# A change to a kernel

A Trainium2 kernel in Tile for eight cores. Each change is traced through the code before it is run; then its result is given, and at the end why.

## The inputs

From the reference program:

~~~python
kernel_name = 'mk_xattn_ffn_d1_seqx_r4_293de5'
~~~

The reference program's inputs, by name, type and shape, before any split over the cores:

~~~text
x: bfloat16 [2, 512, 512]
ctx_2048: bfloat16 [2, 1024, 512]
L0_xattn_Wq: bfloat16 [512, 512]
L0_xattn_bq: bfloat16 [512]
L0_xattn_Wkv: bfloat16 [512, 1024]
L0_xattn_bkv: bfloat16 [1024]
L0_xattn_Wp: bfloat16 [512, 512]
L0_xattn_bp: bfloat16 [512]
L0_ffn_Wg: bfloat16 [8, 512, 512]
L0_ffn_Wu: bfloat16 [8, 512, 512]
L0_ffn_Wd: bfloat16 [8, 512, 512]
L0_ffn_Wr: bfloat16 [512, 8]
L0_ffn_temperature: bfloat16 [1]
~~~

## The kernel

This version passes the check below.

~~~python
import numpy as np
import concourse.bass as bass
import concourse.tile as tile
from concourse import mybir
F32 = mybir.dt.float32
F16 = mybir.dt.float16
BF = mybir.dt.bfloat16
ACT = mybir.ActivationFunctionType
OP = mybir.AluOpType
AX = mybir.AxisListType
RG = [list(range(8))]
H, HD, D = 16, 32, 512
MAGIC = 12582912.0
LN255 = float(np.log(255.0))
QSCALE = float(1.0 / np.sqrt(np.float32(HD)))
CENTER = float(1.0 / np.e)
LOWER = float(np.float32(0.5 - np.log(4.0 / 3.0)))
UPPER = 0.5
L255H = float(np.float16(LN255))
L255L = LN255 - L255H
def input_shard_spec():
    return {
        "L0_ffn_Wg": ("hbm", None, None),
        "L0_ffn_Wu": ("hbm", None, None),
        "L0_ffn_Wd": ("hbm", None, None),
    }
def kernel(tc, ins, outs):
    nc = tc.nc
    V, G, A, T, S = nc.vector, nc.gpsimd, nc.scalar, nc.tensor, nc.sync
    x = ins["x"][:].flatten_outer_dims()
    ctx = ins["ctx_2048"][:].flatten_outer_dims()
    out = outs[0][:].flatten_outer_dims()
    E = mybir.EngineType
    from contextlib import ExitStack
    with ExitStack() as es:
        sb = es.enter_context(tc.sbuf_pool(name="sb", bufs=1))
        wk = es.enter_context(tc.sbuf_pool(name="wk", bufs=2))
        eb = es.enter_context(tc.sbuf_pool(name="eb", bufs=3))
        pa = es.enter_context(tc.psum_pool(name="pa", bufs=2))
        pb = es.enter_context(tc.psum_pool(name="pb", bufs=3))
        pv = es.enter_context(tc.psum_pool(name="pv", bufs=1))
        es.enter_context(tc.manual_schedule(engines={E.PE, E.DVE, E.Activation, E.SP}))
        ctx_sb = [wk.tile([128, 4, D], BF, name="ctx", bufs=3) for c in range(3)]
        def load_ctx(eng, c, t0, t1):
            eng.dma_start(out=ctx_sb[c][:, t0:t1],
                          in_=ctx[c * 512 + t0 * 128:c * 512 + t1 * 128].rearrange("(t p) f -> p t f", p=128))
        load_ctx(A, 0, 0, 2)
        bq_sb = sb.tile([1, D], BF, name="bq_sb")
        A.dma_start(out=bq_sb[:], in_=ins["L0_xattn_bq"][:].unsqueeze(0))
        pid = nc.sync.partition_id()
        x_sb = sb.tile([128, D], BF, name="x_sb")
        S.dma_start(out=x_sb[:], in_=x[bass.ds(pid * 128, 128), :])
        wq_sb = sb.tile([128, 4, D], BF, name="wq_sb")
        S.dma_start(out=wq_sb[:], in_=ins["L0_xattn_Wq"][:].rearrange("(k p) f -> p k f", p=128))
        wkv = ins["L0_xattn_Wkv"][:].rearrange("(k p) f -> p k f", p=128)
        wkv_sb = sb.tile([128, 4, 2, 64], BF, name="wkv_sb")
        bkv_sb = sb.tile([1, 2, 64], BF, name="bkv_sb")
        for a in range(2):
            S.dma_start(out=wkv_sb[:, :, a], in_=wkv[:, :, bass.ds(a * D + pid * 64, 64)])
        load_ctx(S, 0, 2, 4)
        for a in range(2):
            S.dma_start(out=bkv_sb[:, a], in_=ins["L0_xattn_bkv"][:].unsqueeze(0)[:, bass.ds(a * D + pid * 64, 64)])
        for c in range(1, 4):
            if c == 3:
                ctx_sb.append(wk.tile([128, 4, D], BF, name="ctx", bufs=3))
            load_ctx(S, c, 0, 4)
        bp_sb = sb.tile([1, D], BF, name="bp_sb")
        S.dma_start(out=bp_sb[:], in_=ins["L0_xattn_bp"][:].unsqueeze(0))
        tmp_sb = sb.tile([128, 1], BF, name="tmp_sb")
        S.dma_start(out=tmp_sb[:], in_=ins["L0_ffn_temperature"][:].unsqueeze(0).to_broadcast([128, 1]))
        wr_sb = sb.tile([128, 4, 8], BF, name="wr_sb")
        S.dma_start(out=wr_sb[:], in_=ins["L0_ffn_Wr"][:].rearrange("(k p) f -> p k f", p=128))
        half_tab = nc.inline_tensor(np.array([[r % 2] for r in range(8)], np.float32), name="half_tab")
        eh = sb.tile([128, 1], F32, name="eh")
        S.dma_start(out=eh[:], in_=half_tab[:][bass.ds(pid, 1), :].to_broadcast([128, 1]))
        dm = sb.tile([128, D], F16, name="dm")
        V.memset(dm[:], 0.0)
        id16 = sb.tile([128, 128], F16, name="id16")
        idb = sb.tile([128, 128], BF, name="idb")
        id32 = sb.tile([128, 128], F32, name="id32")
        for t in (idb, id16, id32):
            V.memset(t[:], 0.0)
            G.affine_select(out=t[:], in_=t[:], pattern=[[-1, 128]], compare_op=OP.not_equal, fill=1.0,
                            base=0, channel_multiplier=1)
        onesb = sb.tile([1, 128], BF, name="onesb")
        V.memset(onesb[:], 1.0)
        mhalf = sb.tile([128, 1], F32, name="mhalf")
        V.memset(mhalf[:], -0.5)
        qaug = sb.tile([128, 8, 2, 64], F16, name="qaug")
        G.memset(qaug[:], 0.0)
        kaug = sb.tile([128, 16, 2, 64], F16, name="kaug")
        nmz = [sb.tile([128, 2, 64], F16, name=f"nmz{t}") for t in range(2)]
        G.memset(kaug[:, :, :, 32:64], 0.0)
        G.memset(kaug[:, :, :, 32:34], 1.0)
        G.memset(kaug[:, :, :, 34:35], L255H)
        G.memset(kaug[:, :, :, 35:36], L255L)
        for t in range(2):
            G.memset(nmz[t][:], 0.0)
            G.memset(nmz[t][:, :, 34:36], 1.0)
        ltri = sb.tile([128, 8, 8], F32, name="ltri")
        G.memset(ltri[:], 0.0)
        G.affine_select(out=ltri[:], in_=ltri[:], pattern=[[-1, 8], [1, 8]], compare_op=OP.is_ge, fill=1.0,
                        base=0, channel_multiplier=0)
        ones32 = sb.tile([64, 128], F32, name="ones32")
        V.memset(ones32[:], 1.0)
        ones16 = sb.tile([128, 32], F16, name="ones16")
        V.memset(ones16[:], 1.0)
        def warm(n):
            w = pb.tile([128, D], F32, name="warm", tag="pb")
            for _ in range(n):
                T.matmul(w[:], dm[:, 0:128], dm[:], start=True, stop=True)
        def bank(pool, tag, shape, dt=F32, name="ps"):
            return pool.tile(shape, dt, name=name, tag=tag)
        def ln_stats(src, tag):
            st = wk.tile([128, 6], F32, name=f"st{tag}")
            V.bn_stats(out=st[:], in_=src)
            mv = wk.tile([128, 2], F32, name=f"mv{tag}")
            V.bn_aggr(out=mv[:], in_=st[:])
            ve = wk.tile([128, 1], F32, name=f"ve{tag}")
            G.tensor_scalar(out=ve[:], in0=mv[:, 1:2], scalar1=1e-5, scalar2=None, op0=OP.add)
            rs = wk.tile([128, 1], F32, name=f"rs{tag}")
            G.tensor_tensor(out=rs[:], in0=ve[:], in1=mhalf[:], op=OP.pow)
            return mv, rs
        def ln_apply(src, dst, mv, rs):
            V.tensor_scalar(out=dst, in0=src, scalar1=mv[:, 0:1], scalar2=rs[:], op0=OP.subtract, op1=OP.mult)
        def quant_a(ps, shape, pre, tag):
            n = shape[:-1]
            am = wk.tile(n, F32, name=f"am{tag}")
            V.tensor_reduce(out=am[:], in_=ps, axis=AX.X, op=OP.max, apply_absolute_value=True)
            s = wk.tile(n, F32, name=f"qs{tag}")
            V.tensor_scalar(out=s[:], in0=am[:], scalar1=pre / 127.0, scalar2=1e-8, op0=OP.mult, op1=OP.max)
            r = wk.tile(n, F32, name=f"qr{tag}")
            V.reciprocal(out=r[:], in_=s[:])
            if pre != 1.0:
                V.tensor_scalar(out=r[:], in0=r[:], scalar1=pre, scalar2=None, op0=OP.mult)
            ax = len(n)
            tq = wk.tile(shape, F32, name=f"tq{tag}")
            V.tensor_tensor(out=tq[:], in0=ps, in1=r[:].unsqueeze(ax).to_broadcast(shape), op=OP.mult)
            V.tensor_scalar(out=tq[:], in0=tq[:], scalar1=MAGIC, scalar2=MAGIC, op0=OP.add, op1=OP.subtract)
            return tq, s[:].unsqueeze(ax).to_broadcast(shape)
        def quant_b(dst, tq, s):
            V.tensor_tensor(out=dst, in0=tq[:], in1=s, op=OP.mult)
        ctxT, ctps, kvps = {}, {}, {}
        kTf = sb.tile([128, 2048], F16, name="kTf")
        vg = sb.tile([128, 16, 64], F16, name="vg")
        def ctx_transpose(c, t0=0, t1=4):
            if t0 == 0:
                ctps[c] = bank(pa, "pa", [128, 4, 512], BF, "ptc")
            for k in range(4):
                for t in range(t0, t1):
                    T.transpose(ctps[c][:, k, t * 128:(t + 1) * 128], ctx_sb[c][:, t, k * 128:(k + 1) * 128], idb[:])
        def ctx_copy(c, eng, k0, k1):
            if c not in ctxT:
                ctxT[c] = wk.tile([128, 4, 512], BF, name="ctxT")
            eng(out=ctxT[c][:, k0:k1], in_=ctps[c][:, k0:k1])
        def kv_proj(c):
            if c % 2 == 0:
                kvps[c // 2] = bank(pa, "pa", [128, 8, 2, 64], name="kv")
            ps = kvps[c // 2][:, (c % 2) * 4:(c % 2) * 4 + 4]
            T.matmul(ps, onesb[:], bkv_sb[:].unsqueeze(1).to_broadcast([1, 4, 2, 64]), start=True, stop=False,
                     skip_group_check=True)
            for t in range(4):
                for k in range(4):
                    T.matmul(ps[:, t], ctxT[c][:, k, t * 128:(t + 1) * 128], wkv_sb[:, k], start=False,
                             stop=(t == 3 and k == 3), skip_group_check=True)
            A.copy(out=vg[:, c * 4:c * 4 + 4], in_=ps[:, :, 1])
        def k_quant(b):
            t, s_ = quant_a(kvps[b][:, :, 0].rearrange("p t (h d) -> p t h d", d=HD), [128, 8, 2, HD], 1.0, "k")
            quant_b(kaug[:, b * 8:b * 8 + 8, :, 0:HD], t, s_)
        def k_transpose(c):
            p = bank(pb, "pb", [128, 4, 128], F16, "ktp")
            for t in range(4):
                T.transpose(p[:, t], kaug[:, c * 4 + t].rearrange("p h c -> p (h c)"), id16[:])
            A.copy(out=kTf[:, c * 512:(c + 1) * 512], in_=p[:].rearrange("p t f -> p (t f)"))
        warm(8)
        mv1, rs1 = ln_stats(x_sb[:], "1")
        xn = sb.tile([128, D], F16, name="xn")
        ln_apply(x_sb[:], xn[:], mv1, rs1)
        xnT = sb.tile([128, 4, 128], F16, name="xnT")
        ctx_transpose(0, 0, 2)
        warm(3)
        pt = bank(pb, "pb", [128, 4, 128], F16, "ptx")
        for k in range(4):
            T.transpose(pt[:, k], xn[:, k * 128:(k + 1) * 128], id16[:])
        V.tensor_copy(out=xnT[:], in_=pt[:])
        warm(1)
        qp = bank(pb, "pb", [128, D], name="qp")
        T.matmul(qp[:], onesb[:], bq_sb[:], start=True, stop=False)
        for k in range(4):
            T.matmul(qp[:], xnT[:, k], wq_sb[:, k], start=False, stop=(k == 3))
        ctx_transpose(0, 2, 4)
        ctx_copy(0, A.copy, 0, 4)
        tq, sq = quant_a(qp[:].rearrange("p (h d) -> p h d", d=HD), [128, 16, HD], QSCALE, "q")
        quant_b(qaug[:].rearrange("p r h c -> p (r h) c")[:, :, 0:HD], tq, sq)
        ctx_transpose(1)
        ctx_copy(1, A.copy, 0, 2)
        ctx_copy(1, V.tensor_copy, 2, 4)
        kv_proj(0)
        qtp = bank(pb, "pb", [128, 8, 128], F16, "qtp")
        for r in range(8):
            T.transpose(qtp[:, r], qaug[:, r].rearrange("p h c -> p (h c)"), id16[:])
        qts = sb.tile([128, 8, 128], F16, name="qts")
        V.tensor_copy(out=qts[:], in_=qtp[:])
        qTa = sb.tile([128, 8, 128], F16, name="qTa")
        with tc.collective(replica_groups=RG, sems=1, shared_outs=[qTa[:]]) as cc:
            inc = cc.remote_dma_broadcast_einops(qTa[:], qts[:], remote_sem=cc.sems[0], rearrange="R p S f -> S p R f")
            cc.wait_inc(cc.sems[0], inc, acquire=[qTa[:]])
        kv_proj(1)
        ctx_transpose(2)
        ctx_copy(2, A.copy, 0, 2)
        ctx_copy(2, V.tensor_copy, 2, 4)
        k_quant(0)
        ctx_transpose(3)
        ctx_copy(3, A.copy, 0, 4)
        kv_proj(2)
        k_transpose(0)
        k_transpose(1)
        kv_proj(3)
        k_quant(1)
        k_transpose(2)
        k_transpose(3)
        wp_sb = sb.tile([128, 4, D], BF, name="wp_sb")
        G.tensor_copy(out=wp_sb[0:1, 0, 0:1], in_=qTa[0:1, 0, 0:1])
        S.dma_start(out=wp_sb[:], in_=ins["L0_xattn_Wp"][:].rearrange("(r p) f -> p r f", p=128))
        xr = []
        for s in range(2):
            t = sb.tile([128, D], BF, name=f"xr{s}")
            S.dma_start(out=t[:], in_=x[bass.ds(s * 512 + (pid // 2) * 128, 128), :])
            xr.append(t)
        wg_sb = sb.tile([128, 4, 4, D], BF, name="wg_sb")
        wu_sb = sb.tile([128, 4, 4, D], BF, name="wu_sb")
        wd_sb = sb.tile([128, 4, 4, D], BF, name="wd_sb")
        for e in range(4):
            for t, n in ((wg_sb, "L0_ffn_Wg"), (wu_sb, "L0_ffn_Wu"), (wd_sb, "L0_ffn_Wd")):
                S.dma_start(out=t[:, e], in_=ins[n][e].rearrange("(k p) f -> p k f", p=128))
        ats = [sb.tile([128, 8, 64], F16, name=f"ats{s}") for s in range(2)]
        vq = sb.tile([128, 16, 64], F16, name="vq")
        sv = sb.tile([128, 1], F32, name="sv")
        V.memset(sv[:], 1.0)
        NT = 8
        NC = 4 * NT
        LEAD = 6
        bps = {}
        pas, nms, qtbs, ets, rts, accs, c16s = {}, {}, {}, {}, {}, {}, {}
        def afill(m):
            if m >= NC:
                return
            i, j = divmod(m, 4)
            pas[m] = bank(pa, "pa", [128, 2, 512], name="pA")
            for h in range(2):
                T.matmul(pas[m][:, h], qTa[64 * h:64 * h + 64, i], kTf[64 * h:64 * h + 64, j * 512:j * 512 + 512],
                         start=True, stop=True)
        def red(m):
            if m >= NC:
                return
            i, j = divmod(m, 4)
            if j == 0:
                nms[i] = wk.tile([128, 2, 4], F32, name="nm4", bufs=3)
            V.tensor_reduce(out=nms[i][:, :, j:j + 1], in_=pas.pop(m)[:], axis=AX.X, op=OP.max, negate=True)
        def negmax(i):
            V.tensor_reduce(out=nmz[i % 2][:, :, 32:33], in_=nms[i][:], axis=AX.X, op=OP.min)
        def qtr(i):
            qt = bank(pb, "pb", [128, 128], name="qt")
            T.matmul(qt[:], nmz[i % 2][:].rearrange("p h c -> p (h c)"), id16[:], start=True, stop=False)
            T.matmul(qt[:], id16[:], qTa[:, i], start=False, stop=True)
            qtbs[i] = wk.tile([128, 128], F16, name="qTb")
            A.copy(out=qtbs[i][:], in_=qt[:])
        def bfill(n):
            i, j = divmod(n, 4)
            if j % 2 == 0:
                ets[n // 2] = eb.tile([128, 2, 2, 4, 128], F16, name="e")
            ps = [bank(pb, "pb", [128, 4, 128], name="pB") for h in range(2)]
            for c in range(4):
                for h in range(2):
                    k0 = (j * 4 + c) * 128
                    T.matmul(ps[h][:, c], kTf[64 * h:64 * h + 64, k0:k0 + 128], qtbs[i][64 * h:64 * h + 64, :],
                             start=True, stop=True)
            bps[n] = ps
        def bexp(n):
            for h in range(2):
                A.activation(out=ets[n // 2][:, n % 2, h], in_=bps[n][h][:], func=ACT.Exp)
            bps.pop(n)
        def rnd(u):
            rts[u] = eb.tile([128, 2, 2, 4, 128], F16, name="r")
            V.tensor_scalar(out=rts[u][:], in0=ets[u][:], scalar1=MAGIC, scalar2=MAGIC, op0=OP.add, op1=OP.subtract)
        def pvmm(n):
            if n < 0:
                return
            i, j = divmod(n, 4)
            if j == 0:
                accs[i] = bank(pv, "acc", [128, 128], name="acc")
            acc, e, r = accs[i], ets[n // 2], rts[n // 2]
            for c in range(4):
                kt = j * 4 + c
                for h in range(2):
                    T.matmul(acc[32 * h:32 * h + 32], vq[:, kt, 32 * h:32 * h + 32], r[:, n % 2, h, c],
                             start=(kt == 0), stop=(kt == 15), tile_position=(0, 32 * h), skip_group_check=True)
                    T.matmul(acc[64 + 32 * h:96 + 32 * h], ones16[:], e[:, n % 2, h, c],
                             start=(kt == 0), stop=(kt == 15), tile_position=(0, 64 + 32 * h), skip_group_check=True)
        pvss, acts = {}, {}
        def evac(i):
            pvss[i] = wk.tile([128, 128], F32, name="pvs")
            A.activation(out=pvss[i][:], in_=accs[i][:], func=ACT.Copy, scale=sv[:])
        def fin(i):
            acts[i] = bank(pb, "pb", [128, 128], name="acT")
            T.transpose(acts[i][:], pvss[i][:], id32[:])
        def norm(i):
            acT = acts[i]
            dst = ats[i // 4][:, 2 * (i % 4):2 * (i % 4) + 2]
            rec = wk.tile([128, 2], F32, name="rec")
            V.reciprocal(out=rec[:], in_=acT[:, 64:128:32])
            V.tensor_scalar(out=rec[:], in0=rec[:], scalar1=1e-8, scalar2=None, op0=OP.max)
            V.tensor_tensor(out=dst.rearrange("p e (h c) -> p e h c", c=32),
                            in0=acT[:, 0:64].rearrange("p (h c) -> p h c", c=32).unsqueeze(1).to_broadcast([128, 2, 2, 32]),
                            in1=rec[:].unsqueeze(1).unsqueeze(3).to_broadcast([128, 2, 2, 32]), op=OP.mult)
        v3 = vg[:]
        def quant_v():
            vam = wk.tile([128, 64], F32, name="vam")
            V.tensor_reduce(out=vam[:], in_=v3.rearrange("p k c -> p c k"), axis=AX.X, op=OP.max, apply_absolute_value=True)
            vtp = bank(pb, "pb", [64, 128], name="vtp")
            T.transpose(vtp[:], vam[:], id32[:])
            yield
            vmx = wk.tile([64, 1], F32, name="vmx")
            V.tensor_reduce(out=vmx[:], in_=vtp[:], axis=AX.X, op=OP.max)
            V.tensor_scalar(out=sv[0:64], in0=vmx[:], scalar1=1.0 / 127.0, scalar2=1e-8, op0=OP.mult, op1=OP.max)
            yield
            rsv = wk.tile([64, 1], F32, name="rsv")
            V.reciprocal(out=rsv[:], in_=sv[0:64])
            yield
            dg = wk.tile([64, 64], F32, name="dg")
            V.tensor_scalar(out=dg[:], in0=id32[0:64, 0:64], scalar1=rsv[:], scalar2=None, op0=OP.mult)
            vbp = bank(pb, "pb", [128, 64], name="vbp")
            T.matmul(vbp[:], ones32[:], dg[:], start=True, stop=True)
            yield
            vbs = wk.tile([128, 64], F32, name="vbs")
            V.tensor_copy(out=vbs[:], in_=vbp[:])
            yield
            vt = wk.tile([128, 16, 64], F32, name="vt", bufs=1)
            V.tensor_tensor(out=vt[:], in0=v3, in1=vbs[:].unsqueeze(1).to_broadcast([128, 16, 64]), op=OP.mult)
            yield
            V.tensor_scalar(out=vq[:], in0=vt[:], scalar1=MAGIC, scalar2=MAGIC, op0=OP.add, op1=OP.subtract)
        rtmp = sb.tile([128, 1], F32, name="rtmp")
        V.reciprocal(out=rtmp[:], in_=tmp_sb[:])
        V.tensor_scalar(out=rtmp[:], in0=rtmp[:], scalar1=0.5, scalar2=None, op0=OP.mult)
        ehc = sb.tile([128, 1], F32, name="ehc")
        V.tensor_scalar(out=ehc[:], in0=eh[:], scalar1=-1.0, scalar2=1.0, op0=OP.mult, op1=OP.add)
        def small(n, shape, dt=F32):
            return wk.tile(shape, dt, name=n)
        def router(z):
            t = small("rt", [128, 8])
            A.activation(out=t[:], in_=z, func=ACT.Tanh, scale=rtmp[:])
            inh = small("inh", [128, 8])
            V.tensor_scalar(out=inh[:], in0=t[:], scalar1=0.5, scalar2=0.5, op0=OP.mult, op1=OP.add)
            d = small("dist", [128, 8])
            V.tensor_scalar(out=d[:], in0=inh[:], scalar1=CENTER, scalar2=None, op0=OP.subtract)
            V.scalar_tensor_tensor(out=d[:], in0=d[:], scalar=-1.0, in1=d[:], op0=OP.mult, op1=OP.max)
            w1 = small("w1", [128, 8])
            A.activation(out=w1[:], in_=d[:], func=ACT.Exp, scale=-1.0 / 0.1)
            fb = small("fb", [128, 8])
            A.activation(out=fb[:], in_=d[:], func=ACT.Exp, scale=-1.0 / 0.3)
            mk = small("mk", [128, 8])
            V.tensor_scalar(out=mk[:], in0=inh[:], scalar1=LOWER, scalar2=None, op0=OP.is_ge)
            V.scalar_tensor_tensor(out=mk[:], in0=inh[:], scalar=UPPER, in1=mk[:], op0=OP.is_le, op1=OP.mult)
            V.tensor_tensor(out=w1[:], in0=w1[:], in1=mk[:], op=OP.mult)
            ws = small("ws", [128, 1])
            V.tensor_reduce(out=ws[:], in_=w1[:], axis=AX.X, op=OP.add)
            fj = fb[:].unsqueeze(1).to_broadcast([128, 8, 8])
            fi = fb[:].unsqueeze(2).to_broadcast([128, 8, 8])
            gt = small("gt", [128, 8, 8])
            V.tensor_tensor(out=gt[:], in0=fj, in1=fi, op=OP.is_gt)
            eq = small("eq", [128, 8, 8])
            V.tensor_tensor(out=eq[:], in0=fj, in1=fi, op=OP.is_equal)
            V.tensor_tensor(out=eq[:], in0=eq[:], in1=ltri[:], op=OP.mult)
            V.tensor_tensor(out=gt[:], in0=gt[:], in1=eq[:], op=OP.add)
            rk = small("rk", [128, 8])
            V.tensor_reduce(out=rk[:], in_=gt[:], axis=AX.X, op=OP.add)
            V.scalar_tensor_tensor(out=fb[:], in0=rk[:], scalar=1.5, in1=fb[:], op0=OP.is_lt, op1=OP.mult)
            fs = small("fs", [128, 1])
            V.tensor_reduce(out=fs[:], in_=fb[:], axis=AX.X, op=OP.add)
            V.tensor_scalar(out=fs[:], in0=fs[:], scalar1=1e-8, scalar2=None, op0=OP.max)
            V.reciprocal(out=fs[:], in_=fs[:])
            no = small("no", [128, 1])
            V.tensor_scalar(out=no[:], in0=ws[:], scalar1=1e-8, scalar2=None, op0=OP.is_lt)
            ya = small("ya", [128, 1])
            V.tensor_scalar(out=ya[:], in0=no[:], scalar1=-1.0, scalar2=1.0, op0=OP.mult, op1=OP.add)
            V.tensor_tensor(out=no[:], in0=no[:], in1=fs[:], op=OP.mult)
            V.tensor_scalar(out=fb[:], in0=fb[:], scalar1=no[:], scalar2=None, op0=OP.mult)
            V.scalar_tensor_tensor(out=w1[:], in0=w1[:], scalar=ya[:], in1=fb[:], op0=OP.mult, op1=OP.add)
            V.tensor_reduce(out=ws[:], in_=w1[:], axis=AX.X, op=OP.add)
            V.tensor_scalar(out=ws[:], in0=ws[:], scalar1=1e-8, scalar2=None, op0=OP.max)
            V.reciprocal(out=ws[:], in_=ws[:])
            V.tensor_scalar(out=w1[:], in0=w1[:], scalar1=ws[:], scalar2=None, op0=OP.mult)
            wo = small("wo", [128, 4])
            V.tensor_scalar(out=wo[:], in0=w1[:, 0:4], scalar1=ehc[:], scalar2=0.5, op0=OP.mult, op1=OP.mult)
            w2 = small("w2", [128, 4])
            V.tensor_scalar(out=w2[:], in0=w1[:, 4:8], scalar1=eh[:], scalar2=0.5, op0=OP.mult, op1=OP.mult)
            wf = small("wf", [128, 4], F16)
            V.tensor_tensor(out=wf[:], in0=wo[:], in1=w2[:], op=OP.add)
            return wf
        xTs, wbs, x1s, wfs = {}, {}, {}, {}
        def chain(s):
            atr = wk.tile([128, 8, 64], F16, name="atr")
            with tc.collective(replica_groups=RG, sems=1, shared_outs=[atr[:]]) as cc:
                inc = cc.remote_dma_broadcast_einops(atr[:], ats[s][:], remote_sem=cc.sems[0], rearrange="R p S f -> S p R f")
                cc.wait_inc(cc.sems[0], inc, acquire=[atr[:]])
            yield
            pt = bank(pb, "pb", [128, 4, 128], F16, "pta")
            for k in range(4):
                T.transpose(pt[:, k], atr[:, 2 * k:2 * k + 2].rearrange("p r c -> p (r c)"), id16[:])
            atT = wk.tile([128, 4, 128], F16, name="atT")
            A.copy(out=atT[:], in_=pt[:])
            yield
            yp = bank(pb, "pb", [128, D], name="yp")
            T.matmul(yp[:], onesb[:], bp_sb[:], start=True, stop=False)
            for k in range(4):
                T.matmul(yp[:], atT[:, k], wp_sb[:, k], start=False, stop=(k == 3))
            yield
            x1 = wk.tile([128, D], F32, name="x1")
            V.tensor_tensor(out=x1[:], in0=yp[:], in1=xr[s][:], op=OP.add)
            mv, rs = ln_stats(x1[:], "2")
            x1s[s] = x1
            yield
            xn2 = wk.tile([128, D], F16, name="xn2")
            ln_apply(x1[:], xn2[:], mv, rs)
            yield
            pt = bank(pb, "pb", [128, 4, 128], F16, "pt2")
            for k in range(4):
                T.transpose(pt[:, k], xn2[:, k * 128:(k + 1) * 128], id16[:])
            xT = wk.tile([128, 4, 128], F16, name="xT")
            V.tensor_copy(out=xT[:], in_=pt[:])
            xTs[s] = xT
        def weights(s):
            xT = xTs[s]
            zp = bank(pb, "pb", [128, 8], name="zp")
            for k in range(4):
                T.matmul(zp[:], xT[:, k], wr_sb[:, k], start=(k == 0), stop=(k == 3))
            wfs[s] = router(zp[:])
        def wbc(s):
            wf = wfs[s]
            wbp = bank(pb, "pb", [128, 4, 128], name="wbp")
            for e in range(4):
                T.matmul(wbp[:, e], wf[:, e:e + 1].to_broadcast([128, 128]), id16[:], start=True, stop=True)
            wb = wk.tile([128, 4, 1, 128], BF, name="wb")
            A.copy(out=wb[:, :, 0], in_=wbp[:])
            wbs[s] = wb
        h3s, y2s = {}, {}
        def gu(s, e):
            p = bank(pa, "pa", [128, 2, 4, 128], name="gu")
            for a, w in enumerate((wg_sb, wu_sb)):
                for ft in range(4):
                    for k in range(4):
                        T.matmul(p[:, a, ft], w[:, e, k, ft * 128:(ft + 1) * 128], xTs[s][:, k],
                                 start=(k == 0), stop=(k == 3))
            th = wk.tile([128, 4, 128], BF, name="th")
            A.activation(out=th[:], in_=p[:, 0], func=ACT.Tanh, scale=0.5)
            h1 = wk.tile([128, 4, 128], BF, name="h1")
            V.scalar_tensor_tensor(out=h1[:], in0=th[:], scalar=1.0, in1=p[:, 0], op0=OP.add, op1=OP.mult)
            h2 = wk.tile([128, 4, 128], BF, name="h2", bufs=4)
            V.tensor_tensor(out=h2[:], in0=h1[:], in1=p[:, 1], op=OP.mult)
            h3s[s, e] = h2
        def hw(s, e):
            h3 = wk.tile([128, 4, 128], BF, name="h3", bufs=3)
            V.tensor_tensor(out=h3[:], in0=h3s[s, e][:], in1=wbs[s][:, e].to_broadcast([128, 4, 128]), op=OP.mult)
            h3s[s, e] = h3
        def down(s, e):
            if e == 0:
                y2s[s] = bank(pv, "acc", [128, D], name="y2")
            for ft in range(4):
                T.matmul(y2s[s][:], h3s[s, e][:, ft], wd_sb[:, e, ft], start=(e == 0 and ft == 0), stop=(e == 3 and ft == 3))
        def gather(s):
            part = wk.tile([128, D], BF, name="part")
            V.scalar_tensor_tensor(out=part[:], in0=x1s[s][:], scalar=0.5, in1=y2s[s][:], op0=OP.mult, op1=OP.add)
            allp = wk.tile([128, 8, D], BF, name="allp")
            with tc.collective(replica_groups=RG, sems=1, shared_outs=[allp[:]]) as cc:
                inc = cc.remote_dma_broadcast_einops(allp[:], part[:], remote_sem=cc.sems[0], repeat="R p f -> S p R f")
                cc.wait_inc(cc.sems[0], inc, acquire=[allp[:]])
            return allp
        def store(s, allp):
            fo = wk.tile([128, 4, D], BF, name="fo")
            a4 = allp[:].rearrange("p (g e) f -> p g e f", e=2)
            V.tensor_tensor(out=fo[:], in0=a4[:, :, 0], in1=a4[:, :, 1], op=OP.add)
            S.dma_start(out=out[s * 512:(s + 1) * 512].rearrange("(g p) f -> p g f", p=128), in_=fo[:])
        qv = quant_v()
        for m in range(LEAD + 1):
            afill(m)
            if m < 6:
                warm(2)
            if m >= 1:
                red(m - 1)
            if m >= 2:
                next(qv, None)
            if m == 4:
                negmax(0)
        for _ in qv:
            pass
        qtr(0)
        bfill(0)
        ca = chain(0)
        for n in range(NC):
            i, j = divmod(n, 4)
            m = n + LEAD
            pvmm(n - 3)
            if n >= 8 and j == 0:
                norm(i - 2)
            if n == 20:
                next(ca)
            afill(m + 1)
            bexp(n)
            red(m)
            if m % 4 == 3 and m < NC:
                negmax(m // 4)
            if n % 2 == 0 and n >= 2:
                rnd(n // 2 - 1)
            if n >= 4 and j == 2:
                evac(i - 1)
            if n >= 7 and j == 3:
                fin(i - 1)
            if n + 1 < NC:
                bfill(n + 1)
            if n >= 24:
                next(ca, None)
            if m % 4 == 0 and m <= NC and n > 0:
                qtr(m // 4 - 1)
            if n == 30:
                gu(0, 0)
        rnd(15)
        norm(6)
        for n in range(NC - 3, NC):
            pvmm(n)
        evac(7)
        fin(7)
        norm(7)
        c1 = chain(1)
        next(c1)
        weights(0)
        gu(0, 1)
        wbc(0)
        hw(0, 0)
        hw(0, 1)
        gu(0, 2)
        down(0, 0)
        down(0, 1)
        next(c1, None)
        next(c1, None)
        next(c1, None)
        gu(0, 3)
        hw(0, 2)
        hw(0, 3)
        down(0, 2)
        next(c1, None)
        next(c1, None)
        down(0, 3)
        a0 = gather(0)
        gu(1, 0)
        weights(1)
        gu(1, 1)
        gu(1, 2)
        store(0, a0)
        wbc(1)
        hw(1, 0)
        hw(1, 1)
        down(1, 0)
        down(1, 1)
        gu(1, 3)
        hw(1, 2)
        hw(1, 3)
        down(1, 2)
        down(1, 3)
        store(1, gather(1))
~~~

## The check

Each version is built for the chip and then run in the instruction-level simulator with its race detector on. The run must end, and the outputs must be finite and agree with the reference within bounds. A version can fail by a data race, a semaphore race, a deadlock, NaN or inf, wrong values, a read of memory that it has not written, or a refusal by the build. The simulator fills memory that was never written with NaN and refuses most reads of bytes that still belong to an earlier tile. Tile gives a tile its slot at its first write; tiles of one tag take their slots in the order in which the code first writes them, while other ready work may be reordered; a deadlock over slots is found when the kernel is built. The race detector takes semaphore waits and drains, with what follows from them, as order. Queue order serves between TensorE's matmuls and transposes, except in the row-tile case below; on another engine it does not order a compute instruction's write after an earlier compute instruction's read, whatever the distance. It also counts as data races, when nothing orders them, two engines on one PSUM bank and 32-partition quadrant, reads included; two matmuls from different row tiles of one tiling mode into one bank and quadrant; and two Pool instructions in which different Q7 cores both read or both write the same 16 partitions, the cores being counted from each operand's start partition. A wait on an engine's compute instruction covers its earlier compute instructions. Most reads of SBUF or PSUM bytes last written under another tensor's name are refused, padding included.

## Change 1, to the kernel above

~~~diff
--- before.py
+++ after.py
@@ -69,10 +69,18 @@
         tmp_sb = sb.tile([128, 1], BF, name="tmp_sb")
         S.dma_start(out=tmp_sb[:], in_=ins["L0_ffn_temperature"][:].unsqueeze(0).to_broadcast([128, 1]))
         wr_sb = sb.tile([128, 4, 8], BF, name="wr_sb")
-        S.dma_start(out=wr_sb[:], in_=ins["L0_ffn_Wr"][:].rearrange("(k p) f -> p k f", p=128))
-        half_tab = nc.inline_tensor(np.array([[r % 2] for r in range(8)], np.float32), name="half_tab")
-        eh = sb.tile([128, 1], F32, name="eh")
-        S.dma_start(out=eh[:], in_=half_tab[:][bass.ds(pid, 1), :].to_broadcast([128, 1]))
+        wrv = ins["L0_ffn_Wr"][:].rearrange("(k p) f -> p k f", p=128)
+        S.dma_start(out=wr_sb[:, :, 0:4], in_=wrv[:, :, bass.ds((pid % 2) * 4, 4)])
+        S.dma_start(out=wr_sb[:, :, 4:8], in_=wrv[:, :, bass.ds(4 - (pid % 2) * 4, 4)])
+        tab = np.zeros((8, 8, 8), np.float32)
+        for c in range(8):
+            g = [(a + 4 * (c % 2)) % 8 for a in range(8)]
+            for a in range(8):
+                for b in range(8):
+                    tab[c, a, b] = float(g[b] < g[a])
+        order_tab = nc.inline_tensor(tab.reshape(8, 64), name="order_tab")
+        ltri = sb.tile([128, 8, 8], F32, name="ltri")
+        S.dma_start(out=ltri[:].rearrange("p i j -> p (i j)"), in_=order_tab[:][bass.ds(pid, 1), :].to_broadcast([128, 64]))
         dm = sb.tile([128, D], F16, name="dm")
         V.memset(dm[:], 0.0)
         id16 = sb.tile([128, 128], F16, name="id16")
@@ -97,10 +105,8 @@
         for t in range(2):
             G.memset(nmz[t][:], 0.0)
             G.memset(nmz[t][:, :, 34:36], 1.0)
-        ltri = sb.tile([128, 8, 8], F32, name="ltri")
-        G.memset(ltri[:], 0.0)
-        G.affine_select(out=ltri[:], in_=ltri[:], pattern=[[-1, 8], [1, 8]], compare_op=OP.is_ge, fill=1.0,
-                        base=0, channel_multiplier=0)
+        dbias = sb.tile([128, 1], F32, name="dbias")
+        G.memset(dbias[:], 0.5 - CENTER)
         ones32 = sb.tile([64, 128], F32, name="ones32")
         V.memset(ones32[:], 1.0)
         ones16 = sb.tile([128, 32], F16, name="ones16")
@@ -127,16 +133,22 @@
             n = shape[:-1]
             am = wk.tile(n, F32, name=f"am{tag}")
             V.tensor_reduce(out=am[:], in_=ps, axis=AX.X, op=OP.max, apply_absolute_value=True)
+            yield
             s = wk.tile(n, F32, name=f"qs{tag}")
             V.tensor_scalar(out=s[:], in0=am[:], scalar1=pre / 127.0, scalar2=1e-8, op0=OP.mult, op1=OP.max)
+            yield
             r = wk.tile(n, F32, name=f"qr{tag}")
             V.reciprocal(out=r[:], in_=s[:])
+            yield
             if pre != 1.0:
                 V.tensor_scalar(out=r[:], in0=r[:], scalar1=pre, scalar2=None, op0=OP.mult)
+                yield
             ax = len(n)
             tq = wk.tile(shape, F32, name=f"tq{tag}")
             V.tensor_tensor(out=tq[:], in0=ps, in1=r[:].unsqueeze(ax).to_broadcast(shape), op=OP.mult)
+            yield
             V.tensor_scalar(out=tq[:], in0=tq[:], scalar1=MAGIC, scalar2=MAGIC, op0=OP.add, op1=OP.subtract)
+            yield
             return tq, s[:].unsqueeze(ax).to_broadcast(shape)
         def quant_b(dst, tq, s):
             V.tensor_tensor(out=dst, in0=tq[:], in1=s, op=OP.mult)
@@ -154,19 +166,27 @@
                 ctxT[c] = wk.tile([128, 4, 512], BF, name="ctxT")
             eng(out=ctxT[c][:, k0:k1], in_=ctps[c][:, k0:k1])
         def kv_proj(c):
-            if c % 2 == 0:
-                kvps[c // 2] = bank(pa, "pa", [128, 8, 2, 64], name="kv")
-            ps = kvps[c // 2][:, (c % 2) * 4:(c % 2) * 4 + 4]
-            T.matmul(ps, onesb[:], bkv_sb[:].unsqueeze(1).to_broadcast([1, 4, 2, 64]), start=True, stop=False,
+            kvps[c] = bank(pb, "pb", [128, 4, 2, 64], name="kv")
+            ps = kvps[c]
+            T.matmul(ps[:], onesb[:], bkv_sb[:].unsqueeze(1).to_broadcast([1, 4, 2, 64]), start=True, stop=False,
                      skip_group_check=True)
             for t in range(4):
                 for k in range(4):
                     T.matmul(ps[:, t], ctxT[c][:, k, t * 128:(t + 1) * 128], wkv_sb[:, k], start=False,
                              stop=(t == 3 and k == 3), skip_group_check=True)
             A.copy(out=vg[:, c * 4:c * 4 + 4], in_=ps[:, :, 1])
-        def k_quant(b):
-            t, s_ = quant_a(kvps[b][:, :, 0].rearrange("p t (h d) -> p t h d", d=HD), [128, 8, 2, HD], 1.0, "k")
-            quant_b(kaug[:, b * 8:b * 8 + 8, :, 0:HD], t, s_)
+        def k_quant(c):
+            t, s_ = yield from quant_a(kvps[c][:, :, 0].rearrange("p t (h d) -> p t h d", d=HD), [128, 4, 2, HD], 1.0, "k")
+            quant_b(kaug[:, c * 4:c * 4 + 4, :, 0:HD], t, s_)
+        def q_quant():
+            tq, sq = yield from quant_a(qp[:].rearrange("p (h d) -> p h d", d=HD), [128, 16, HD], QSCALE, "q")
+            quant_b(qaug[:].rearrange("p r h c -> p (r h) c")[:, :, 0:HD], tq, sq)
+        def run(*gens):
+            gens = list(gens)
+            while gens:
+                for g in list(gens):
+                    if next(g, 0) == 0:
+                        gens.remove(g)
         def k_transpose(c):
             p = bank(pb, "pb", [128, 4, 128], F16, "ktp")
             for t in range(4):
@@ -190,11 +210,9 @@
             T.matmul(qp[:], xnT[:, k], wq_sb[:, k], start=False, stop=(k == 3))
         ctx_transpose(0, 2, 4)
         ctx_copy(0, A.copy, 0, 4)
-        tq, sq = quant_a(qp[:].rearrange("p (h d) -> p h d", d=HD), [128, 16, HD], QSCALE, "q")
-        quant_b(qaug[:].rearrange("p r h c -> p (r h) c")[:, :, 0:HD], tq, sq)
+        run(q_quant())
         ctx_transpose(1)
-        ctx_copy(1, A.copy, 0, 2)
-        ctx_copy(1, V.tensor_copy, 2, 4)
+        ctx_copy(1, A.copy, 0, 4)
         kv_proj(0)
         qtp = bank(pb, "pb", [128, 8, 128], F16, "qtp")
         for r in range(8):
@@ -205,20 +223,18 @@
         with tc.collective(replica_groups=RG, sems=1, shared_outs=[qTa[:]]) as cc:
             inc = cc.remote_dma_broadcast_einops(qTa[:], qts[:], remote_sem=cc.sems[0], rearrange="R p S f -> S p R f")
             cc.wait_inc(cc.sems[0], inc, acquire=[qTa[:]])
+        ctx_transpose(2)
         kv_proj(1)
-        ctx_transpose(2)
         ctx_copy(2, A.copy, 0, 2)
+        run(k_quant(0))
         ctx_copy(2, V.tensor_copy, 2, 4)
-        k_quant(0)
         ctx_transpose(3)
+        k_transpose(0)
+        kv_proj(2)
         ctx_copy(3, A.copy, 0, 4)
-        kv_proj(2)
-        k_transpose(0)
+        run(k_quant(1))
         k_transpose(1)
         kv_proj(3)
-        k_quant(1)
-        k_transpose(2)
-        k_transpose(3)
         wp_sb = sb.tile([128, 4, D], BF, name="wp_sb")
         G.tensor_copy(out=wp_sb[0:1, 0, 0:1], in_=qTa[0:1, 0, 0:1])
         S.dma_start(out=wp_sb[:], in_=ins["L0_xattn_Wp"][:].rearrange("(r p) f -> p r f", p=128))
@@ -257,6 +273,16 @@
             if j == 0:
                 nms[i] = wk.tile([128, 2, 4], F32, name="nm4", bufs=3)
             V.tensor_reduce(out=nms[i][:, :, j:j + 1], in_=pas.pop(m)[:], axis=AX.X, op=OP.max, negate=True)
+        def red_copy(m):
+            c16s[m] = wk.tile([128, 2, 512], F16, name="c16")
+            A.copy(out=c16s[m][:], in_=pas.pop(m)[:])
+        def red16(m):
+            i, j = divmod(m, 4)
+            c = c16s.pop(m)
+            for h in range(2):
+                jk = wk.tile([128, 512], F16, name="junk")
+                V.tensor_scalar(out=jk[:], in0=c[:, h], scalar1=-1.0, scalar2=None, op0=OP.mult, op1=OP.min,
+                                accum_out=nms[i][:, h, j:j + 1])
         def negmax(i):
             V.tensor_reduce(out=nmz[i % 2][:, :, 32:33], in_=nms[i][:], axis=AX.X, op=OP.min)
         def qtr(i):
@@ -342,62 +368,64 @@
         rtmp = sb.tile([128, 1], F32, name="rtmp")
         V.reciprocal(out=rtmp[:], in_=tmp_sb[:])
         V.tensor_scalar(out=rtmp[:], in0=rtmp[:], scalar1=0.5, scalar2=None, op0=OP.mult)
-        ehc = sb.tile([128, 1], F32, name="ehc")
-        V.tensor_scalar(out=ehc[:], in0=eh[:], scalar1=-1.0, scalar2=1.0, op0=OP.mult, op1=OP.add)
         def small(n, shape, dt=F32):
             return wk.tile(shape, dt, name=n)
-        def router(z):
+        wfs = {}
+        def router(s, z):
             t = small("rt", [128, 8])
             A.activation(out=t[:], in_=z, func=ACT.Tanh, scale=rtmp[:])
+            d = small("dist", [128, 8])
+            A.activation(out=d[:], in_=t[:], func=ACT.Abs, scale=0.5, bias=dbias[:])
+            fb = small("fb", [128, 8])
+            A.activation(out=fb[:], in_=d[:], func=ACT.Exp, scale=-1.0 / 0.3)
+            w1 = small("w1", [128, 8])
+            A.activation(out=w1[:], in_=d[:], func=ACT.Exp, scale=-1.0 / 0.1)
             inh = small("inh", [128, 8])
             V.tensor_scalar(out=inh[:], in0=t[:], scalar1=0.5, scalar2=0.5, op0=OP.mult, op1=OP.add)
-            d = small("dist", [128, 8])
-            V.tensor_scalar(out=d[:], in0=inh[:], scalar1=CENTER, scalar2=None, op0=OP.subtract)
-            V.scalar_tensor_tensor(out=d[:], in0=d[:], scalar=-1.0, in1=d[:], op0=OP.mult, op1=OP.max)
-            w1 = small("w1", [128, 8])
-            A.activation(out=w1[:], in_=d[:], func=ACT.Exp, scale=-1.0 / 0.1)
-            fb = small("fb", [128, 8])
-            A.activation(out=fb[:], in_=d[:], func=ACT.Exp, scale=-1.0 / 0.3)
+            yield
             mk = small("mk", [128, 8])
             V.tensor_scalar(out=mk[:], in0=inh[:], scalar1=LOWER, scalar2=None, op0=OP.is_ge)
+            yield
             V.scalar_tensor_tensor(out=mk[:], in0=inh[:], scalar=UPPER, in1=mk[:], op0=OP.is_le, op1=OP.mult)
-            V.tensor_tensor(out=w1[:], in0=w1[:], in1=mk[:], op=OP.mult)
-            ws = small("ws", [128, 1])
-            V.tensor_reduce(out=ws[:], in_=w1[:], axis=AX.X, op=OP.add)
+            yield
             fj = fb[:].unsqueeze(1).to_broadcast([128, 8, 8])
             fi = fb[:].unsqueeze(2).to_broadcast([128, 8, 8])
+            eq = small("eq", [128, 8, 8])
+            V.tensor_tensor(out=eq[:], in0=fj, in1=fi, op=OP.is_equal)
+            yield
             gt = small("gt", [128, 8, 8])
             V.tensor_tensor(out=gt[:], in0=fj, in1=fi, op=OP.is_gt)
-            eq = small("eq", [128, 8, 8])
-            V.tensor_tensor(out=eq[:], in0=fj, in1=fi, op=OP.is_equal)
+            yield
             V.tensor_tensor(out=eq[:], in0=eq[:], in1=ltri[:], op=OP.mult)
+            yield
+            ws = small("ws", [128, 1])
+            V.scalar_tensor_tensor(out=w1[:], in0=w1[:], scalar=1.0, in1=mk[:], op0=OP.mult, op1=OP.mult, accum_out=ws[:])
+            yield
             V.tensor_tensor(out=gt[:], in0=gt[:], in1=eq[:], op=OP.add)
+            yield
+            no = small("no", [128, 1])
+            V.tensor_scalar(out=no[:], in0=ws[:], scalar1=1e-8, scalar2=None, op0=OP.is_lt)
+            yield
             rk = small("rk", [128, 8])
             V.tensor_reduce(out=rk[:], in_=gt[:], axis=AX.X, op=OP.add)
+            yield
+            ya = small("ya", [128, 1])
+            V.tensor_scalar(out=ya[:], in0=ws[:], scalar1=1e-8, scalar2=None, op0=OP.is_ge)
+            yield
             V.scalar_tensor_tensor(out=fb[:], in0=rk[:], scalar=1.5, in1=fb[:], op0=OP.is_lt, op1=OP.mult)
-            fs = small("fs", [128, 1])
-            V.tensor_reduce(out=fs[:], in_=fb[:], axis=AX.X, op=OP.add)
-            V.tensor_scalar(out=fs[:], in0=fs[:], scalar1=1e-8, scalar2=None, op0=OP.max)
-            V.reciprocal(out=fs[:], in_=fs[:])
-            no = small("no", [128, 1])
-            V.tensor_scalar(out=no[:], in0=ws[:], scalar1=1e-8, scalar2=None, op0=OP.is_lt)
-            ya = small("ya", [128, 1])
-            V.tensor_scalar(out=ya[:], in0=no[:], scalar1=-1.0, scalar2=1.0, op0=OP.mult, op1=OP.add)
-            V.tensor_tensor(out=no[:], in0=no[:], in1=fs[:], op=OP.mult)
+            yield
             V.tensor_scalar(out=fb[:], in0=fb[:], scalar1=no[:], scalar2=None, op0=OP.mult)
-            V.scalar_tensor_tensor(out=w1[:], in0=w1[:], scalar=ya[:], in1=fb[:], op0=OP.mult, op1=OP.add)
-            V.tensor_reduce(out=ws[:], in_=w1[:], axis=AX.X, op=OP.add)
+            yield
+            V.scalar_tensor_tensor(out=w1[:], in0=w1[:], scalar=ya[:], in1=fb[:], op0=OP.mult, op1=OP.add, accum_out=ws[:])
+            yield
             V.tensor_scalar(out=ws[:], in0=ws[:], scalar1=1e-8, scalar2=None, op0=OP.max)
+            yield
             V.reciprocal(out=ws[:], in_=ws[:])
-            V.tensor_scalar(out=w1[:], in0=w1[:], scalar1=ws[:], scalar2=None, op0=OP.mult)
-            wo = small("wo", [128, 4])
-            V.tensor_scalar(out=wo[:], in0=w1[:, 0:4], scalar1=ehc[:], scalar2=0.5, op0=OP.mult, op1=OP.mult)
-            w2 = small("w2", [128, 4])
-            V.tensor_scalar(out=w2[:], in0=w1[:, 4:8], scalar1=eh[:], scalar2=0.5, op0=OP.mult, op1=OP.mult)
+            yield
             wf = small("wf", [128, 4], F16)
-            V.tensor_tensor(out=wf[:], in0=wo[:], in1=w2[:], op=OP.add)
-            return wf
-        xTs, wbs, x1s, wfs = {}, {}, {}, {}
+            V.tensor_scalar(out=wf[:], in0=w1[:, 0:4], scalar1=ws[:], scalar2=0.5, op0=OP.mult, op1=OP.mult)
+            wfs[s] = wf
+        xTs, wbs, x1s = {}, {}, {}
         def chain(s):
             atr = wk.tile([128, 8, 64], F16, name="atr")
             with tc.collective(replica_groups=RG, sems=1, shared_outs=[atr[:]]) as cc:
@@ -430,11 +458,10 @@
             V.tensor_copy(out=xT[:], in_=pt[:])
             xTs[s] = xT
         def weights(s):
-            xT = xTs[s]
             zp = bank(pb, "pb", [128, 8], name="zp")
             for k in range(4):
-                T.matmul(zp[:], xT[:, k], wr_sb[:, k], start=(k == 0), stop=(k == 3))
-            wfs[s] = router(zp[:])
+                T.matmul(zp[:], xTs[s][:, k], wr_sb[:, k], start=(k == 0), stop=(k == 3))
+            return router(s, zp[:])
         def wbc(s):
             wf = wfs[s]
             wbp = bank(pb, "pb", [128, 4, 128], name="wbp")
@@ -444,13 +471,18 @@
             A.copy(out=wb[:, :, 0], in_=wbp[:])
             wbs[s] = wb
         h3s, y2s = {}, {}
-        def gu(s, e):
-            p = bank(pa, "pa", [128, 2, 4, 128], name="gu")
-            for a, w in enumerate((wg_sb, wu_sb)):
-                for ft in range(4):
-                    for k in range(4):
-                        T.matmul(p[:, a, ft], w[:, e, k, ft * 128:(ft + 1) * 128], xTs[s][:, k],
-                                 start=(k == 0), stop=(k == 3))
+        gus = {}
+        def gum(s, e, f0, f1):
+            if f0 == 0:
+                gus[s, e] = bank(pa, "pa", [128, 2, 4, 128], name="gu")
+            for f in range(f0, f1):
+                a, ft = divmod(f, 4)
+                w = (wg_sb, wu_sb)[a]
+                for k in range(4):
+                    T.matmul(gus[s, e][:, a, ft], w[:, e, k, ft * 128:(ft + 1) * 128], xTs[s][:, k],
+                             start=(k == 0), stop=(k == 3))
+        def gua(s, e):
+            p = gus.pop((s, e))
             th = wk.tile([128, 4, 128], BF, name="th")
             A.activation(out=th[:], in_=p[:, 0], func=ACT.Tanh, scale=0.5)
             h1 = wk.tile([128, 4, 128], BF, name="h1")
@@ -462,108 +494,161 @@
             h3 = wk.tile([128, 4, 128], BF, name="h3", bufs=3)
             V.tensor_tensor(out=h3[:], in0=h3s[s, e][:], in1=wbs[s][:, e].to_broadcast([128, 4, 128]), op=OP.mult)
             h3s[s, e] = h3
-        def down(s, e):
-            if e == 0:
-                y2s[s] = bank(pv, "acc", [128, D], name="y2")
-            for ft in range(4):
-                T.matmul(y2s[s][:], h3s[s, e][:, ft], wd_sb[:, e, ft], start=(e == 0 and ft == 0), stop=(e == 3 and ft == 3))
+        def down(s, e, cols=(0, 1)):
+            if e == 0 and 0 in cols:
+                y2s[s, 0] = bank(pv, "acc", [128, 256], name="y2a")
+            if e == 0 and 1 in cols:
+                y2s[s, 1] = bank(pb, "pb", [128, 256], name="y2b")
+            for c in cols:
+                for ft in range(4):
+                    T.matmul(y2s[s, c][:], h3s[s, e][:, ft], wd_sb[:, e, ft, c * 256:(c + 1) * 256],
+                             start=(e == 0 and ft == 0), stop=(e == 3 and ft == 3))
         def gather(s):
-            part = wk.tile([128, D], BF, name="part")
-            V.scalar_tensor_tensor(out=part[:], in0=x1s[s][:], scalar=0.5, in1=y2s[s][:], op0=OP.mult, op1=OP.add)
-            allp = wk.tile([128, 8, D], BF, name="allp")
-            with tc.collective(replica_groups=RG, sems=1, shared_outs=[allp[:]]) as cc:
-                inc = cc.remote_dma_broadcast_einops(allp[:], part[:], remote_sem=cc.sems[0], repeat="R p f -> S p R f")
-                cc.wait_inc(cc.sems[0], inc, acquire=[allp[:]])
+            part = wk.tile([128, 2, 256], BF, name="part")
+            allp = wk.tile([128, 2, 8, 256], BF, name="allp")
+            with tc.collective(replica_groups=RG, sems=2, shared_outs=[allp[:]]) as cc:
+                for c in range(2):
+                    V.scalar_tensor_tensor(out=part[:, c], in0=x1s[s][:, c * 256:(c + 1) * 256], scalar=0.5,
+                                           in1=y2s[s, c][:], op0=OP.mult, op1=OP.add)
+                    inc = cc.remote_dma_broadcast_einops(allp[:, c], part[:, c], remote_sem=cc.sems[c],
+                                                         repeat="R p f -> S p R f")
+                    cc.wait_inc(cc.sems[c], inc, acquire=[allp[:, c]])
             return allp
         def store(s, allp):
-            fo = wk.tile([128, 4, D], BF, name="fo")
-            a4 = allp[:].rearrange("p (g e) f -> p g e f", e=2)
-            V.tensor_tensor(out=fo[:], in0=a4[:, :, 0], in1=a4[:, :, 1], op=OP.add)
-            S.dma_start(out=out[s * 512:(s + 1) * 512].rearrange("(g p) f -> p g f", p=128), in_=fo[:])
+            for c in range(2):
+                fo = wk.tile([128, 4, 256], BF, name="fo")
+                a4 = allp[:, c].rearrange("p (g e) f -> p g e f", e=2)
+                V.tensor_tensor(out=fo[:], in0=a4[:, :, 0], in1=a4[:, :, 1], op=OP.add)
+                S.dma_start(out=out[s * 512:(s + 1) * 512, c * 256:(c + 1) * 256].rearrange("(g p) f -> p g f", p=128),
+                            in_=fo[:])
         qv = quant_v()
-        for m in range(LEAD + 1):
-            afill(m)
-            if m < 6:
-                warm(2)
-            if m >= 1:
-                red(m - 1)
-            if m >= 2:
-                next(qv, None)
-            if m == 4:
-                negmax(0)
+        afill(0)
+        afill(1)
+        run(k_quant(2))
+        k_transpose(2)
+        red(0)
+        afill(2)
+        run(k_quant(3))
+        k_transpose(3)
+        red(1)
+        afill(3)
+        next(qv)
+        red(2)
+        afill(4)
+        next(qv)
+        red(3)
+        next(qv)
+        negmax(0)
+        qtr(0)
+        afill(5)
+        bfill(0)
+        next(qv)
+        red(4)
+        next(qv)
+        red_copy(5)
+        afill(6)
         for _ in qv:
             pass
-        qtr(0)
-        bfill(0)
+        red16(5)
         ca = chain(0)
+        rt = iter(())
         for n in range(NC):
             i, j = divmod(n, 4)
             m = n + LEAD
+            helped = m % 4 == 1 and m < NC
             pvmm(n - 3)
             if n >= 8 and j == 0:
                 norm(i - 2)
             if n == 20:
                 next(ca)
+            if helped:
+                red_copy(m)
             afill(m + 1)
             bexp(n)
-            red(m)
+            if not helped:
+                red(m)
             if m % 4 == 3 and m < NC:
                 negmax(m // 4)
             if n % 2 == 0 and n >= 2:
                 rnd(n // 2 - 1)
+            if helped:
+                red16(m)
             if n >= 4 and j == 2:
                 evac(i - 1)
             if n >= 7 and j == 3:
                 fin(i - 1)
             if n + 1 < NC:
                 bfill(n + 1)
-            if n >= 24:
+            if n >= 22:
                 next(ca, None)
+            if n == 28:
+                rt = weights(0)
+            if n >= 28:
+                for _ in range(5):
+                    next(rt, None)
+            if n >= 28:
+                gum(0, 0, 2 * (n - 28), 2 * (n - 28) + 2)
             if m % 4 == 0 and m <= NC and n > 0:
                 qtr(m // 4 - 1)
-            if n == 30:
-                gu(0, 0)
+        gua(0, 0)
+        for _ in rt:
+            pass
+        pvmm(29)
         rnd(15)
-        norm(6)
-        for n in range(NC - 3, NC):
-            pvmm(n)
+        wbc(0)
+        pvmm(30)
+        pvmm(31)
+        gum(0, 1, 0, 4)
         evac(7)
+        hw(0, 0)
         fin(7)
         norm(7)
         c1 = chain(1)
         next(c1)
-        weights(0)
-        gu(0, 1)
-        wbc(0)
-        hw(0, 0)
+        gum(0, 1, 4, 8)
+        down(0, 0)
+        gua(0, 1)
         hw(0, 1)
-        gu(0, 2)
-        down(0, 0)
+        next(c1)
+        gum(0, 2, 0, 4)
+        next(c1)
+        gum(0, 2, 4, 8)
+        next(c1)
+        gua(0, 2)
+        hw(0, 2)
         down(0, 1)
+        next(c1)
+        gum(0, 3, 0, 4)
         next(c1, None)
-        next(c1, None)
-        next(c1, None)
-        gu(0, 3)
-        hw(0, 2)
+        gum(0, 3, 4, 8)
+        rt = weights(1)
+        next(rt)
+        gua(0, 3)
         hw(0, 3)
         down(0, 2)
-        next(c1, None)
-        next(c1, None)
+        gum(1, 0, 0, 8)
         down(0, 3)
         a0 = gather(0)
-        gu(1, 0)
-        weights(1)
-        gu(1, 1)
-        gu(1, 2)
-        store(0, a0)
+        for _ in range(6):
+            next(rt, None)
+        gum(1, 1, 0, 8)
+        gua(1, 0)
+        for _ in rt:
+            pass
+        gum(1, 2, 0, 8)
         wbc(1)
+        gua(1, 1)
         hw(1, 0)
         hw(1, 1)
         down(1, 0)
+        gum(1, 3, 0, 8)
         down(1, 1)
-        gu(1, 3)
+        gua(1, 2)
         hw(1, 2)
+        gua(1, 3)
         hw(1, 3)
+        store(0, a0)
         down(1, 2)
-        down(1, 3)
+        down(1, 3, (0,))
+        down(1, 3, (1,))
         store(1, gather(1))
~~~

### Trace

1. Hunks in order.
- `wr_sb` is loaded as two column halves chosen by `pid % 2`. `eh` goes, and `ltri` now comes by DMA from `order_tab`.
- `dbias` is added on G.
- `quant_a` becomes a generator with yields.
- `kv_proj` takes one `pb` bank per chunk (was `pa`). `k_quant` works per chunk, and `q_quant` and `run` are new.
- The projection phase is reordered.
- `red_copy`/`red16` add tags `c16` and `junk` in `wk`.
- `router` is a generator using `ACT.Abs` and `accum_out`; `ehc` is dropped.
- `gu` splits into `gum`/`gua` (`pa`). `down` splits y2 over `pv` and `pb`. `gather` uses two semaphores, and `store` two column halves.
- The lead-in, main loop and tail are rewritten, among them the lines around `norm`.

2. Does the permuted router give the same weights? Before, odd cores used `w1[:, 4:8]` and even cores `w1[:, 0:4]`. Now columns 0:4 hold experts `(pid % 2) * 4` onward, so `wf` from `w1[:, 0:4]` is this core's half. The old `ltri` was 1 where j < i. The table holds `g[b] < g[a]`, with a as i and b as j, which is the same tie rule in original expert order. The distance |0.5t + 0.5 − CENTER| equals the old one. The removed `fs` scale cancels, because the final `ws` normalises, and when `no` is 1 `ya` is 0. `ltri` is written whole by `S.dma_start` before the router reads it. Closed.

3. Does taking the max over fp16 copies alter values? `negmax` already writes `nmz`, which is F16. Rounding is monotone, so the max of rounded scores is the rounded max; negation is exact. `red16(5)` writes `nms[1][:, h, 1:2]`, and `red(4)` made `nms[1]` before it. Closed by the F16 `nmz`.

4. `pb` has three slots; are there four live tiles in the projection phase? kv0 then qtp (copied out); kv1 beside kv0; `k_quant(0)` ends kv0. Then ktp beside kv1, kv2 beside kv1, `k_quant(1)` ends kv1, ktp beside kv2, kv3 beside kv2. At most two or three are live. In the lead-in, vtp, qt, the two pB tiles and vbp peak at three. `pa` holds pas0 and pas1, `red(0)` precedes `afill(2)`, `red(3)` precedes `afill(5)`, and `red_copy(5)` precedes `afill(6)`. `afill(2)` follows `k_transpose(2)` and `afill(3)` follows `k_transpose(3)`, so kTf is written. Closed.

5. The loop, with `next(ca)` from n = 22. At n = 23 `fin(4)` allocates acT, `bfill(24)` two pB tiles, and `next(ca)` then writes yp: a fourth tile. Is that a deadlock? The slot for yp is freed by `norm(4)` on V or `bexp(24)` on A, both at n = 24. `norm(4)` needs only `fin(4)`, earlier on TensorE. Earlier work on V at n = 23, `red16(29)`, needs `red_copy(29)`, fed by `afill(29)`, also earlier. Nothing in that path needs yp, so TensorE only stalls. Then `bfill(25)` uses the two freed pB slots beside yp. Closed as no cycle.

6. n = 28: `norm(5)` ends acT, `bfill(29)` takes two slots and zp the third. The first `next(rt)` reads zp and ends it. The router needs 17 `next` calls and gets 20 over n = 28 to 31, so `wfs[0]` exists before `wbc(0)`. `gum(0, 0, ...)` covers f = 0..8 in four trips, and `pa` is free since `red(31)` at n = 25. `xTs[0]` is set at n = 26. Closed.

7. The removed block: `rnd(15)`, `norm(6)`, then `pvmm` for 29, 30 and 31. The new tail has `pvmm(29)`, `rnd(15)`, `wbc(0)`, `pvmm(30)`, `pvmm(31)`, so the three products remain. Where is `norm(6)`? The loop calls `norm(i - 2)` when `n >= 8 and j == 0`: n = 8 gives norm(0), n = 20 gives norm(3), n = 28 (i = 7) gives norm(5). n = 32 is outside `range(NC)`. The tail calls only `norm(7)`. No other call exists.

8. Who writes the bytes of tile 6? `norm` writes `ats[i // 4][:, 2 * (i % 4):2 * (i % 4) + 2]`. For i = 4, 5, 7 these are `ats[1][:, 0:2]`, `[:, 2:4]` and `[:, 6:8]`. For i = 6 it is `[:, 4:6]`, which now has no writer. `ats` comes from `sb`, allocated with no memset, so the 2 × 64 fp16 values (256 bytes) in each partition stay unwritten. `fin(6)` still makes acT at n = 31, but nothing reads it.

9. Is the range read? `chain(1)` sends `ats[s][:]` whole: `remote_dma_broadcast_einops(atr[:], ats[s][:], ... rearrange="R p S f -> S p R f")`. S runs over all eight destinations, so slices 4 and 5 go to cores 4 and 5. The send reads unwritten memory on every core and every schedule. On cores 4 and 5, `atr` would carry the NaN fill into the transposes. The semaphore wait does not help, since no writer exists.

10. The rest, briefly. y2b lives in `pb` from `down(0, 0)` to `gather(0)`; beside it pta, yp, pt2 and zp come one at a time. y2a follows `evac(7)` in `pv`. `gum(1, 2)` follows `gua(1, 0)` and `gum(1, 3)` follows `gua(1, 1)`, so `pa` holds two. Each half of `gather` has its own semaphore and its own `allp[:, c]`, as the Trainium skill (DMA: Bandwidth & Descriptors) advises with one semaphore per in-flight slot. y2a and y2b each fit in a 2 KiB bank, the limit the PSUM page gives for a matmul output. SBUF grows by `c16` (4 KiB) and `junk` (2 KiB), while `fo` shrinks by 4 KiB and the k scratch halves. No other fault.

11. Weighing. The lost `norm(6)` is certain on every schedule. It is met first at the send in `chain(1)`, as a read of never-written `ats[1][:, 4:6]`; NaN downstream is its consequence and the nearest other label. The forecast is a failure by reading unwritten memory.

Verdict before the run: it reads memory that it has not written, or goes out of bounds (chance of passing: 3 in 100).

### Result

The version read memory that it had not written, or went out of bounds.

~~~text
concourse.bass_interp.WorkerFailure: Worker process crashed during simulation: 1 (exit code 1), 7 (exit code 1)
Worker 1 raised RuntimeError: Attempt to read data for sbuf tensor ats1_462 (id: 65) accessed memory that's uninitialized
(The other workers' errors are in this exception's `raised`, and on stderr.)
~~~

## Trying a fix

Steps 7 to 9 of the trace found this fault: `ats1_462` is `ats[1]`, whose columns `4:6` lost their only writer, `norm(6)`, so the send in `chain(1)` reads them unwritten, as workers 1 and 7 report.

~~~diff
--- before.py
+++ after.py
@@ -596,4 +596,5 @@
         pvmm(29)
         rnd(15)
+        norm(6)
         wbc(0)
         pvmm(30)
~~~

All four pairs of `ats[1]` are written before `chain(1)` sends them. `norm(6)` needs only `fin(6)`, issued at n = 31, so it adds no cycle; it also ends that `acT` before the tail takes more `pb` slots. `rec` has two buffers, and no space is added. What remains is a fault after the send that the read hid, in the split gather or the reordered tail; the trace closed those, so passing is likely. Chance of passing: 88 in 100.

The patched version passed the check.

The run confirms that `norm(6)` after `rnd(15)` cures the fault in the simulator; the patched version was not run on a chip. It writes the missing attention result, adds only the waits of that data and of the `pb` slot of its `acT`, and gives up no part of the change. No other place needs mending. The cause's "as workers 1 and 7 report" goes too far: the `ats1_462` error printed is worker 1's, and worker 7 shows only exit code 1.

## Why change 1 failed

The deciding rule, that a version can fail by a read of memory that it has not written, comes from the check's text. Before the change the old tail protected these lines: it called `norm(6)` and `norm(7)` ahead of `chain(1)`, so the whole-tile send found every slice written.

A chip would be harmed too (not run): cores 4 and 5 would build their second token tile's attention from stale SBUF bytes, giving wrong output.

The trace in hindsight. The forecast was right, by the right cause. Steps 7 to 9 decided it: the `norm` calls were counted by loop index, the missing one mapped to `[:, 4:6]`, and the whole-tile send found.

The patched version differs by that one call and passes the check with the rest of the change in place, so the lost `norm(6)` was the whole of this failure in the simulator.

To carry over. When a software-pipelined loop's tail is rewritten, list for each stage the indices the loop covers and those the tail must drain, and match them against every slice that a later whole-tile read takes.
